# A change to a kernel

A Trainium2 kernel in raw Bass. Each change is traced through the code before it is run; then its result is given, and at the end why.

## The inputs

The reference program's inputs, by name, type and shape:

~~~text
L0_attn_x: float32 [16, 256, 128]
L0_attn_Wq: float32 [128, 128]
L0_attn_bq: float32 [128]
L0_attn_Wk: float32 [128, 128]
L0_attn_bk: float32 [128]
L0_attn_Wv: float32 [128, 128]
L0_attn_bv: float32 [128]
L0_attn_Wo: float32 [128, 128]
L0_attn_bo: float32 [128]
L0_ffn_gate_w: float32 [32, 128]
L0_ffn_gate_bias: float32 [32]
L0_ffn_expert_gate: float32 [32, 64, 128]
L0_ffn_expert_up: float32 [32, 64, 128]
L0_ffn_expert_down: float32 [32, 128, 64]
L0_ffn_shared_gate: float32 [128, 128]
L0_ffn_shared_up: float32 [128, 128]
L0_ffn_shared_down: float32 [128, 128]
~~~

## The kernel

This version passes the check below.

~~~python
import concourse.bass as bass
from concourse import mybir
from contextlib import ExitStack
TOKENS, DIM = 4096, 128
SEQ, HEADS, HEAD_DIM = 256, 16, 8
EXPERTS, INTER = 32, 64
EXPERT_GROUPS, TOP_K, TOP_GROUPS = 4, 8, 2
ROUTED_SCALING = 2.5
LN_EPS = 1e-5
GROUP = 512
GROUPS = TOKENS // GROUP
TILES = GROUP // 128
SEQS = GROUP // SEQ
CHUNK = 64
CHUNKS = SEQ // CHUNK
QUADS = HEADS // 4
BLOCKS = EXPERTS * INTER // 128 + 1
ROUTED = BLOCKS - 1
PIECES = 4
PIECE = ROUTED // PIECES
SLOTS = BLOCKS
LAG = 3
EARLY_LOWS = (0, 1, 2, 16)
OUT_SLOTS = (6, 7)
POOL_LOWS = (9, 10, 11)
VECTOR_LOWS = BLOCKS - len(POOL_LOWS)
CONST_COLS = {"ident": 128, "block": 128, "tri": 64, "ones": 16, "lower": 16, "head": 4}
def attention_moe_kernel(nc, xT_d, x_d, attn_w_d, attn_cols_d, bo_d, gate_bias_d,
                         up_d, down_d, const_d, out_d):
    F32, F32R = mybir.dt.float32, mybir.dt.float32r
    ALU = mybir.AluOpType
    ACT = mybir.ActivationFunctionType
    AX = mybir.AxisListType
    ctx = ExitStack()
    with ctx:
        def sb(name, shape, dt=F32):
            return ctx.enter_context(nc.sbuf_tensor(name, shape, dt))
        def sem(name):
            return ctx.enter_context(nc.semaphore(name))
        const = sb("const", [128, sum(CONST_COLS.values())])
        at, views = 0, {}
        for name, n in CONST_COLS.items():
            views[name] = const[:, at:at + n]
            at += n
        ident, block_mask, tri = views["ident"], views["block"], views["tri"]
        head_ones, lower, in_quad = views["ones"], views["lower"], views["head"]
        attn_w = sb("attn_w", [128, 4 * DIM + EXPERTS])
        wqT, wkT, wvT, woT = (attn_w[:, i * DIM:(i + 1) * DIM] for i in range(4))
        gate_wT = attn_w[:, 4 * DIM:4 * DIM + EXPERTS]
        attn_cols = sb("attn_cols", [128, 3])
        row_bias = sb("row_bias", [128, DIM])
        gate_bias = sb("gate_bias", [128, EXPERTS])
        bv_wide = sb("bv_wide", [128, 128])
        gate_hi = sb("gate_hi", [128, BLOCKS * 128], F32R)
        gate_lo = sb("gate_lo", [128, BLOCKS * 128], F32R)
        up_hi = sb("up_hi", [128, BLOCKS * 128], F32R)
        up_lo = sb("up_lo", [128, BLOCKS * 128], F32R)
        down_hi = sb("down_hi", [128, BLOCKS * 128], F32R)
        down_lo = sb("down_lo", [128, BLOCKS * 128], F32R)
        neg_half = sb("neg_half", [128, TILES])
        xT = sb("xT", [128, GROUP])
        qT, kT = sb("qT", [128, GROUP]), sb("kT", [128, GROUP])
        k_sum = sb("k_sum", [128, GROUP])
        q_heads = sb("q_heads", [128, 4, GROUP])
        v_pair = sb("v_pair", [128, SEQS * CHUNKS * QUADS, 4, 16])
        v_tok = sb("v_tok", [128, TILES, DIM])
        k_tok = sb("k_tok", [128, TILES, DIM])
        kv_blocks = sb("kv_blocks", [128, SEQS, CHUNKS - 1, 128])
        probs = sb("probs", [128, SEQS, QUADS, CHUNKS, 2, CHUNK])
        inv_den = sb("inv_den", [128, TILES * HEADS])
        inv_wide = sb("inv_wide", [128, TILES * HEADS, HEAD_DIM])
        inv_denT = sb("inv_denT", [128, GROUP])
        attnT = sb("attnT", [128, GROUP])
        x_tok = sb("x_tok", [128, TILES, DIM])
        x_bias = sb("x_bias", [128, TILES, DIM])
        stats = sb("stats", [128, TILES, 6])
        mean_var = sb("mean_var", [128, TILES, 2])
        var1, rstd1 = sb("var1", [128, TILES]), sb("rstd1", [128, TILES])
        x1 = [sb(f"x1_{u}", [128, TILES, DIM]) for u in range(2)]
        x1T = sb("x1T", [128, GROUP])
        x1_hi = [sb(f"x1_hi{u}", [128, GROUP], F32R) for u in range(2)]
        x1_lo = [sb(f"x1_lo{u}", [128, GROUP], F32R) for u in range(2)]
        NE = TILES * EXPERTS
        NG = TILES * EXPERT_GROUPS
        choice = sb("choice", [128, NE])
        top_of_group = sb("top_of_group", [128, NG, 8])
        masked = sb("masked", [128, NE])
        own_score = sb("own_score", [128, NG])
        top_vals = sb("top_vals", [128, TILES, 8])
        replaced = sb("replaced", [128, NE])
        weight = sb("weight", [128, NE])
        weightT = sb("weightT", [EXPERTS, GROUP])
        weight_wide = sb("weight_wide", [128, 2 * PIECE, GROUP])
        units = [sb(f"units{i}", [128, GROUP]) for i in range(3)]
        hidden_hi = [sb(f"hidden_hi{i}", [128, GROUP], F32R) for i in range(3)]
        hidden_lo = [sb(f"hidden_lo{i}", [128, GROUP], F32R) for i in range(3)]
        yT = sb("yT", [128, GROUP])
        stats2 = sb("stats2", [128, TILES, 6])
        mean_var2 = sb("mean_var2", [128, TILES, 2])
        var2, rstd2 = sb("var2", [128, TILES]), sb("rstd2", [128, TILES])
        neg_mean2, shift2 = sb("neg_mean2", [128, TILES]), sb("shift2", [128, TILES])
        out_sb = sb("out_sb", [128, TILES, DIM])
        gate_raw = weight_wide[:, :, :].rearrange("p b t -> p (b t)")[:, 0:BLOCKS * 128]
        up_raw = sb("up_raw", [128, BLOCKS * 128])[:, :]
        down_raw = sb("down_raw", [128, BLOCKS * 128])[:, :]
        weight_d = nc.dram_tensor("weight_d", (2, EXPERTS, GROUP), F32).ap()
        banks = [ctx.enter_context(nc.psum_tensor(f"bank{i}", [128, 512], F32)) for i in range(8)]
        up_banks = banks[0:3]
        y_bank = banks[3]
        mid_banks = banks[4:6]
        work_bank = banks[6]
        o_bank = banks[7]
        seq_banks = (o_bank, work_bank)
        def score_bank(m, i):
            return (mid_banks + up_banks + [y_bank] + mid_banks)[i] if m == 0 else ([o_bank, work_bank] + mid_banks)[i % QUADS]
        def turn_bank(m):
            return work_bank if m == 0 else mid_banks[1]
        resid = mid_banks[0][:, :].rearrange("p (a c) -> p a c", a=TILES)
        route = mid_banks[0]
        exp_neg, score = route[:, 0:NE], route[:, NE:2 * NE]
        ahead = route[:, 2 * NE:3 * NE].rearrange("p (k t h) -> p k t h", t=2, h=EXPERT_GROUPS)
        group_score = route[:, 3 * NE:3 * NE + NG]
        group_rank = route[:, 3 * NE + NG:3 * NE + 2 * NG]
        weight_sum = route[:, 3 * NE + 2 * NG:3 * NE + 2 * NG + TILES]
        apart, const_loaded, zeroed, w_attn_loaded = (sem(n) for n in ("apart", "const_loaded", "zeroed", "w_attn_loaded"))
        gate_loaded, up_loaded, down_loaded, gate_split, up_split, down_split, setup_chain = (
            sem(n) for n in ("gate_loaded", "up_loaded", "down_loaded", "gate_split", "up_split", "down_split", "setup_chain"))
        bias_mm, bias_done, xT_loaded, q_proj = (sem(n) for n in ("bias_mm", "bias_done", "xT_loaded", "q_proj"))
        q_exp, k_proj, k_exp, q_masked = (sem(n) for n in ("q_exp", "k_proj", "k_exp", "q_masked"))
        v_proj, v_copied, v_spread, kT_turned = (sem(n) for n in ("v_proj", "v_copied", "v_spread", "kT_turned"))
        kT_copied, kv_ready, kv_odd_ready, kv_copied, k_scanned = (
            sem(n) for n in ("kT_copied", "kv_ready", "kv_odd_ready", "kv_copied", "k_scanned"))
        qk_sum_done, scores_ready, probs_done, o_ready = (sem(n) for n in ("qk_sum_done", "scores_ready", "probs_done", "o_ready"))
        den_ready, inv_done, inv_widened, inv_turned = (sem(n) for n in ("den_ready", "inv_done", "inv_widened", "inv_turned"))
        inv_copied, attn_done, proj_ready, x_tok_loaded = (sem(n) for n in ("inv_copied", "attn_done", "proj_ready", "x_tok_loaded"))
        x_bias_done, resid_done, ln_chain, var1_done = (sem(n) for n in ("x_bias_done", "resid_done", "ln_chain", "var1_done"))
        rstd1_done, x1_done, x1_turned, x1T_copied = (sem(n) for n in ("rstd1_done", "x1_done", "x1_turned", "x1T_copied"))
        x1_hi_done, x1_lo_done, gate_ready, gate_exp = (sem(n) for n in ("x1_hi_done", "x1_lo_done", "gate_ready", "gate_exp"))
        route_chain, weight_done, weight_turned, weightT_copied = (sem(n) for n in ("route_chain", "weight_done", "weight_turned", "weightT_copied"))
        weight_written, g_ready, u_ready, silu_done = (sem(n) for n in ("weight_written", "g_ready", "u_ready", "silu_done"))
        gated_done, hidden_done, down_done, y_copied = (sem(n) for n in ("gated_done", "hidden_done", "down_done", "y_copied"))
        hidden_hi_done, hidden_lo_done, pool_lo_done = (sem(n) for n in ("hidden_hi_done", "hidden_lo_done", "pool_lo_done"))
        y_turned, resid2_done, ln2_chain, var2_done = (sem(n) for n in ("y_turned", "resid2_done", "ln2_chain", "var2_done"))
        rstd2_done, neg_mean2_done, shift2_done = (sem(n) for n in ("rstd2_done", "neg_mean2_done", "shift2_done"))
        out_done, out_stored = (sem(n) for n in ("out_done", "out_stored"))
        wide_loaded = [sem(f"wide_loaded{p}") for p in range(PIECES)]
        def reached(count):
            return max(count, 0)
        def vector_lows(n):
            return n + 1 - sum(i <= n for i in POOL_LOWS)
        def schedule(slot):
            def steps(g, *slots, ffn=False, mid=False, front=False, tail=False):
                for n in slots:
                    slot(n, g, g % 2, ffn=ffn, mid=mid, front=front, tail=tail)
            steps(-2, *range(5, SLOTS), front=True)
            steps(-1, *range(7), mid=True)
            steps(-1, 5, 10, front=True)
            steps(-1, *range(7, 14), mid=True)
            steps(-1, 11, 12, 13, front=True)
            steps(0, 0, ffn=True)
            steps(-1, 14, front=True)
            steps(0, 1, ffn=True)
            steps(-1, 14, 16, mid=True)
            steps(-1, 15, 16, front=True)
            steps(0, 0, mid=True)
            steps(0, 2, ffn=True)
            steps(0, 1, 2, mid=True)
            steps(0, *range(3, SLOTS), ffn=True, mid=True, front=True)
            for g in range(1, GROUPS + 1):
                steps(g, *range(SLOTS), ffn=g < GROUPS, mid=g < GROUPS - 1, front=g < GROUPS - 2, tail=True)
        block = ctx.enter_context(nc.Block())
        @block.sync
        def _(sp):
            sp.dma_start(attn_w[:, :], attn_w_d).then_inc(w_attn_loaded, 16)
            sp.dma_start(attn_cols[:, :], attn_cols_d).then_inc(w_attn_loaded, 16)
            def slot(n, g, u, ffn, mid, front, tail):
                m, f = g + 1, g + 2
                if front and n == 5:
                    at = f * GROUP
                    sp.wait_ge(v_proj, reached(SEQS * f))
                    sp.sem_inc(apart, 1)
                    sp.dma_start(xT[:, :], xT_d[:, at:at + GROUP]).then_inc(xT_loaded, 16)
                if mid and m > 0 and n == 0:
                    load_rows(m)
                if g == -2 and n == 5:
                    sp.dma_start(const[:, :], const_d).then_inc(const_loaded, 16)
                    sp.dma_start(row_bias[:, :], bo_d.partition_broadcast(128)).then_inc(const_loaded, 16)
                    sp.dma_start(gate_bias[:, :], gate_bias_d.partition_broadcast(128)).then_inc(const_loaded, 16)
                    load_rows(0)
                    sp.dma_start(gate_raw, up_d[:, 0:BLOCKS * 128]).then_inc(gate_loaded, 16)
                    sp.dma_start(up_raw, up_d[:, BLOCKS * 128:2 * BLOCKS * 128]).then_inc(up_loaded, 16)
                    sp.dma_start(down_raw, down_d).then_inc(down_loaded, 16)
                if tail and n == 7:
                    t = g - 1
                    at = t * GROUP
                    sp.wait_ge(out_done, reached(2 * (t + 1)))
                    sp.sem_inc(apart, 1)
                    sp.dma_start(out_d[at:at + GROUP, :].rearrange("(a p) c -> p a c", p=128),
                                 out_sb[:, :, :]).then_inc(out_stored, 16)
                if ffn and n in (5, 9):
                    load_wide(2 + (n - 5) // 4, g, u)
                if mid and n == 14:
                    for p in range(PIECES):
                        sp.wait_ge(wide_loaded[p], reached(32 * m))
                        sp.sem_inc(apart, 1)
                    sp.wait_ge(weightT_copied, reached(m + 1))
                    sp.sem_inc(apart, 1)
                    sp.dma_start(weight_d[1 - u], weightT[:, :]).then_inc(weight_written, 16)
                if mid and n == 16:
                    for p in range(2):
                        load_wide(p, m, 1 - u)
            def load_rows(m):
                sp.wait_ge(x_bias_done, reached(m))
                sp.sem_inc(apart, 1)
                sp.dma_start(x_tok[:, :, :], x_d[m * GROUP:(m + 1) * GROUP, :].rearrange("(a p) c -> p a c", p=128)
                             ).then_inc(x_tok_loaded, 16)
            def load_wide(p, g, u):
                sp.wait_ge(weight_written, reached(16 * (g + 1)))
                sp.sem_inc(apart, 1)
                if g == 0:
                    sp.wait_ge(gate_split, 2)
                    sp.sem_inc(apart, 1)
                sp.wait_ge(hidden_done, reached(ROUTED * g + PIECE * (p - 1)))
                sp.sem_inc(apart, 1)
                src = weight_d[u].rearrange("(b e) t -> e b t", e=2)
                for e in range(2):
                    sp.dma_start(weight_wide[64 * e:64 * e + 64, PIECE * (p % 2):PIECE * (p % 2 + 1), :],
                                 src[e, PIECE * p:PIECE * (p + 1), :].partition_broadcast(64)
                                 ).then_inc(wide_loaded[p], 16)
            schedule(slot)
            sp.wait_ge(out_stored, 16 * GROUPS)
        @block.tensor
        def _(pe):
            def mm(out, lhsT, rhs, start=True, stop=True, **k):
                return nc.tensor.matmul(out, lhsT, rhs, start=start, stop=stop, **k)
            pe.wait_ge(w_attn_loaded, 32)
            pe.wait_ge(setup_chain, 1)
            mm(mid_banks[0][:, 0:DIM], bv_wide[:, :], woT).then_inc(bias_mm, 1)
            def up(n, g, u):
                if n == 0:
                    pe.wait_ge(x1_hi_done, reached(g + 1))
                    pe.wait_ge(x1_lo_done, reached(g + 1))
                if g == 0 and n == 0:
                    pe.wait_ge(gate_split, 2)
                    pe.wait_ge(up_split, 2)
                cols = slice(128 * n, 128 * n + 128)
                for k, hi, lo, ready in ((2 * n, gate_hi, gate_lo, g_ready), (2 * n + 1, up_hi, up_lo, u_ready)):
                    before = k - 3
                    if before < 0:
                        before = {0: 2 * BLOCKS - 1, 1: 2 * BLOCKS - 3, 2: 2 * BLOCKS - 2}[k]
                        base = BLOCKS * (g - 1)
                    else:
                        base = BLOCKS * g
                    if before % 2:
                        pe.wait_ge(gated_done, reached(base + before // 2 + 1))
                    else:
                        pe.wait_ge(silu_done, reached(base + before // 2 + 1))
                    out = up_banks[k % 3][:, :]
                    mm(out, hi[:, cols], x1_hi[u][:, :], stop=False)
                    mm(out, hi[:, cols], x1_lo[u][:, :], start=False, stop=False)
                    mm(out, lo[:, cols], x1_hi[u][:, :], start=False).then_inc(ready, 1)
            def down(n, g):
                if n in POOL_LOWS:
                    pe.wait_ge(pool_lo_done, reached(len(POOL_LOWS) * g + POOL_LOWS.index(n) + 1))
                else:
                    pe.wait_ge(hidden_lo_done, reached(VECTOR_LOWS * g + vector_lows(n)))
                if g == 0 and n == 0:
                    pe.wait_ge(down_split, 2)
                if n == 0:
                    pe.wait_ge(y_copied, reached(g))
                cols, h = slice(128 * n, 128 * n + 128), n % 3
                mm(y_bank[:, :], down_hi[:, cols], hidden_hi[h][:, :], start=n == 0, stop=False)
                mm(y_bank[:, :], down_hi[:, cols], hidden_lo[h][:, :], start=False, stop=False)
                mm(y_bank[:, :], down_lo[:, cols], hidden_hi[h][:, :], start=False, stop=n == BLOCKS - 1
                   ).then_inc(down_done, 1)
            def scores(m, b, quads):
                for c in range(CHUNKS):
                    t = slice(b * SEQ + c * CHUNK, b * SEQ + (c + 1) * CHUNK)
                    for half in range(2):
                        for q in quads:
                            rows = slice(32 * q, 32 * q + 32)
                            last = mm(score_bank(m, QUADS * b + q)[64 * half:64 * half + 64, 128 * c:128 * c + 128],
                                      kT[rows, t], q_heads[rows, half:4:2, t])
                            if c == CHUNKS - 1 and half == 1:
                                last.then_inc(scores_ready, 1)
            def between_chunks(m, b):
                if b == 0:
                    pe.wait_ge(k_exp, reached(m + 1))
                    pe.wait_ge(q_exp, reached(m + 1))
                    pe.wait_ge(kv_copied, reached(SEQS * (m + 1)))
                    if m > 0:
                        pe.wait_ge(probs_done, SEQS * QUADS * m + QUADS + 1)
                for c in range(CHUNKS - 1):
                    t = slice(b * SEQ + (c + 1) * CHUNK, (b + 1) * SEQ)
                    mm(o_bank[:, t], kv_blocks[:, b, c, :], qT[:, t], start=c == 0, stop=False,
                       skip_group_check=True)
            def within_chunks(m, b):
                pe.wait_ge(probs_done, reached(SEQS * QUADS * m + QUADS * (b + 1)))
                pe.wait_ge(v_spread, reached(SEQS * m + b + 1))
                for c in range(CHUNKS):
                    t = slice(b * SEQ + c * CHUNK, b * SEQ + (c + 1) * CHUNK)
                    for pair in range(2):
                        for q in range(QUADS):
                            v = v_pair[:, (b * CHUNKS + 2 * (c % 2) + c // 2) * QUADS + q, 2 * pair:2 * pair + 2, :]
                            last = mm(o_bank[32 * q:32 * q + 32, t], v, probs[:, b, q, c, pair, :],
                                      start=False, stop=pair == 1, skip_group_check=True)
                if b == SEQS - 1:
                    last.then_inc(o_ready, 1)
            def slot(n, g, u, ffn, mid, front, tail):
                m, f = g + 1, g + 2
                if tail and n == 0:
                    down(BLOCKS - LAG, g - 1)
                if ffn:
                    up(n, g, u)
                if tail and 0 < n < LAG:
                    down(BLOCKS - LAG + n, g - 1)
                if mid and n == 10:
                    pe.wait_ge(x1T_copied, reached(m + 1))
                    pe.wait_ge(x1_done, reached(m + 1))
                    for i in range(TILES):
                        last = mm(mid_banks[0][:, EXPERTS * i:EXPERTS * (i + 1)],
                                  x1T[:, 128 * i:128 * i + 128], gate_wT)
                    last.then_inc(gate_ready, 1)
                if ffn and n >= LAG:
                    down(n - LAG, g)
                if tail and n == 3:
                    t = g - 1
                    pe.wait_ge(kv_copied, reached(SEQS * min(t + 3, GROUPS)))
                    pe.wait_ge(y_copied, reached(t + 1))
                    if mid:
                        pe.wait_ge(probs_done, SEQS * QUADS * m + QUADS + 2)
                    for i in range(TILES):
                        last = nc.tensor.transpose(work_bank[:, 128 * i:128 * i + 128],
                                                   yT[:, 128 * i:128 * i + 128], ident)
                    last.then_inc(y_turned, 1)
                if mid and n == 0:
                    pe.wait_ge(qk_sum_done, reached(m + 1))
                    if m == 0:
                        pe.wait_ge(kv_copied, SEQS)
                    else:
                        pe.wait_ge(probs_done, reached(SEQS * QUADS * m + 2))
                    for i in range(TILES):
                        last = mm(work_bank[:, HEADS * i:HEADS * i + HEADS],
                                  k_sum[:, 128 * i:128 * i + 128], head_ones)
                    last.then_inc(den_ready, 1)
                if mid and n == 1:
                    if m == 0:
                        pe.wait_ge(probs_done, 2)
                        scores(m, 1, (2, 3))
                    else:
                        pe.wait_ge(probs_done, SEQS * QUADS * m + QUADS)
                        pe.wait_ge(inv_done, m + 1)
                        scores(m, 1, range(QUADS))
                if mid and n == 2:
                    between_chunks(m, 0)
                    within_chunks(m, 0)
                if mid and n == 3:
                    between_chunks(m, 1)
                if mid and n == (3 if m == 0 else 4):
                    pe.wait_ge(inv_widened, reached(m + 1))
                    if m > 0:
                        pe.wait_ge(probs_done, reached(SEQS * QUADS * (m + 1)))
                    for i in range(TILES):
                        wide = inv_wide[:, HEADS * i:HEADS * (i + 1), :].rearrange("p h d -> p (h d)")
                        last = nc.tensor.transpose(turn_bank(m)[:, 128 * i:128 * i + 128], wide, ident)
                    last.then_inc(inv_turned, 1)
                if mid and n == 3:
                    within_chunks(m, 1)
                if mid and n == 6:
                    pe.wait_ge(attn_done, reached(m + 1))
                    for i in range(TILES):
                        last = mm(mid_banks[0][:, 128 * i:128 * i + 128], attnT[:, 128 * i:128 * i + 128], woT)
                    last.then_inc(proj_ready, 1)
                if mid and n == 9:
                    pe.wait_ge(x1_done, reached(m + 1))
                    pe.wait_ge(inv_copied, reached(m + 1))
                    for i in range(TILES):
                        last = nc.tensor.transpose(mid_banks[1][:, 128 * i:128 * i + 128],
                                                   x1[1 - u][:, i, :], ident)
                    last.then_inc(x1_turned, 1)
                if front and n == 10:
                    pe.wait_ge(attn_done, reached(f))
                    pe.wait_ge(xT_loaded, reached(16 * (f + 1)))
                    mm(o_bank[:, :], wkT, xT[:, :]).then_inc(k_proj, 1)
                    pe.wait_ge(resid2_done, reached(f - 1))
                    pe.wait_ge(kv_copied, reached(SEQS * f))
                    if f == 1:
                        pe.wait_ge(inv_copied, 1)
                    mm(work_bank[:, :], wqT, xT[:, :]).then_inc(q_proj, 1)
                if front and n == 11:
                    for b in range(SEQS):
                        if b == 0:
                            pe.wait_ge(k_exp, reached(f + 1))
                        else:
                            pe.wait_ge(q_exp, reached(f + 1))
                        for i in range(2):
                            t = slice(SEQ * b + 128 * i, SEQ * b + 128 * i + 128)
                            last = mm(seq_banks[b][:, 128 * i:128 * i + 128], xT[:, t], wvT)
                        last.then_inc(v_proj, 1)
                if front and n == 13:
                    if g == -2:
                        pe.wait_ge(const_loaded, 48)
                    for b in range(SEQS):
                        pe.wait_ge(v_copied, reached(SEQS * f + b + 1))
                        pe.sem_inc(apart, 1)
                        for i in range(2):
                            t = slice(SEQ * b + 128 * i, SEQ * b + 128 * i + 128)
                            last = nc.tensor.transpose(seq_banks[b][:, SEQ + 128 * i:SEQ + 128 * i + 128], kT[:, t], ident)
                        last.then_inc(kT_turned, 1)
                if mid and n == 14:
                    pe.wait_ge(weight_done, reached(m + 1))
                    pe.wait_ge(x1_hi_done, reached(m + 1))
                    for i in range(TILES):
                        last = nc.tensor.transpose(mid_banks[1][0:EXPERTS, 128 * i:128 * i + 128],
                                                   weight[:, EXPERTS * i:EXPERTS * (i + 1)], ident)
                    last.then_inc(weight_turned, 1)
                if front and n == 14:
                    pe.wait_ge(v_copied, reached(SEQS * (f + 1)))
                    pe.wait_ge(kT_copied, reached(SEQS * (f + 1)))
                    for b, c in ((0, 0), (0, 1), (0, 2), (1, 1), (1, 0), (1, 2)):
                        rows, i = slice(64 * (c % 2), 64 * (c % 2) + 64), 2 * b + c // 2
                        at = 128 * b if c % 2 else SEQ * b + 64 * c
                        last = mm(seq_banks[c % 2][:, at:at + 128], k_tok[rows, i, :], v_tok[rows, i, :])
                        if (b, c) in ((1, 1), (1, 2)):
                            last.then_inc(kv_ready if c == 2 else kv_odd_ready, 1)
                if front and n == 16:
                    if f == 0:
                        pe.wait_ge(bias_done, 1)
                    else:
                        pe.wait_ge(kv_copied, SEQS * (f + 1))
                        pe.wait_ge(weightT_copied, f)
                    pe.wait_ge(k_exp, reached(f + 1))
                    pe.wait_ge(q_masked, reached(f + 1))
                    scores(f, 0, range(QUADS))
                    if f == 0:
                        scores(f, 1, (0, 1))
            schedule(slot)
        @block.scalar
        def _(act):
            act.wait_ge(w_attn_loaded, 32)
            def masked_queries(f, *heads):
                act.wait_ge(q_exp, reached(f + 1))
                act.wait_ge(const_loaded, 48)
                for j in heads:
                    last = nc.scalar.activation(q_heads[:, j, :], qT[:, :], ACT.Copy, scale=in_quad[:, j:j + 1])
                if 3 in heads:
                    last.then_inc(q_masked, 1)
            def high_part(n, g):
                if n == 0:
                    act.wait_ge(gated_done, reached(BLOCKS * g + 1))
                else:
                    act.wait_ge(hidden_done, reached(ROUTED * g + n))
                act.wait_ge(down_done, reached(BLOCKS * g + (n - 2 if n >= 3 else {0: -1, 1: 0, 2: -2}[n])))
                nc.scalar.activation(hidden_hi[n % 3][:, :], units[n % 3][:, :], ACT.Copy
                                     ).then_inc(hidden_hi_done, 1)
            def slot(n, g, u, ffn, mid, front, tail):
                m, f = g + 1, g + 2
                if tail and n == 3:
                    t = g - 1
                    act.wait_ge(down_done, reached(BLOCKS * (t + 1)))
                    act.wait_ge(y_turned, reached(t))
                    nc.scalar.activation(yT[:, :], y_bank[:, :], ACT.Copy).then_inc(y_copied, 1)
                if ffn:
                    act.wait_ge(g_ready, reached(BLOCKS * g + n + 1))
                    before = n - 3 if n >= 3 else {0: 15, 1: 16, 2: 14}[n]
                    in_group = g if n >= 3 else g - 1
                    if before in POOL_LOWS:
                        act.wait_ge(pool_lo_done, reached(len(POOL_LOWS) * in_group + POOL_LOWS.index(before) + 1))
                    else:
                        act.wait_ge(hidden_lo_done, reached(VECTOR_LOWS * in_group + vector_lows(before)))
                    nc.scalar.activation(units[n % 3][:, :], up_banks[2 * n % 3][:, :], ACT.Silu
                                         ).then_inc(silu_done, 1)
                if mid and n == 2:
                    act.wait_ge(inv_done, reached(m + 1))
                    act.wait_ge(inv_turned, reached(m))
                    nc.scalar.activation(inv_wide[:, :, :], inv_den[:, :].unsqueeze(2).to_broadcast(
                        [128, TILES * HEADS, HEAD_DIM]), ACT.Copy).then_inc(inv_widened, 1)
                if mid and n == 4:
                    act.wait_ge(inv_turned, reached(m + 1))
                    act.wait_ge(attn_done, reached(m))
                    nc.scalar.activation(inv_denT[:, :], turn_bank(m)[:, :], ACT.Copy).then_inc(inv_copied, 1)
                if mid and n == 9:
                    act.wait_ge(x1_turned, reached(m + 1))
                    act.wait_ge(gate_ready, reached(m))
                    act.wait_ge(x1_lo_done, reached(m))
                    nc.scalar.activation(x1T[:, :], mid_banks[1][:, :], ACT.Copy).then_inc(x1T_copied, 1)
                    act.wait_ge(u_ready, reached(BLOCKS * (m - 1) + 1))
                    nc.scalar.activation(x1_hi[1 - u][:, :], mid_banks[1][:, :], ACT.Copy
                                         ).then_inc(x1_hi_done, 1)
                if mid and n == 10:
                    act.wait_ge(gate_ready, reached(m + 1))
                    act.wait_ge(weight_done, reached(m))
                    nc.scalar.activation(exp_neg, route[:, 0:NE], ACT.Exp, scale=-1.0
                                         ).then_inc(gate_exp, 1)
                if front and n == 10:
                    act.wait_ge(k_proj, reached(f + 1))
                    act.wait_ge(o_ready, reached(f))
                    act.wait_ge(kT_turned, reached(SEQS * f))
                    act.wait_ge(k_scanned, reached(SEQS * f))
                    nc.scalar.activation(kT[:, :], o_bank[:, :], ACT.Exp, bias=attn_cols[:, 1:2]).then_inc(k_exp, 1)
                    act.wait_ge(q_proj, reached(f + 1))
                    act.wait_ge(qk_sum_done, reached(f))
                    nc.scalar.activation(qT[:, :], work_bank[:, :], ACT.Exp, bias=attn_cols[:, 0:1]
                                         ).then_inc(q_exp, 1)
                if front and n in (11, 12):
                    b = n - 11
                    act.wait_ge(v_proj, reached(SEQS * f + b + 1))
                    if b == 0:
                        act.wait_ge(kv_ready, reached(f))
                        act.wait_ge(kv_odd_ready, reached(f))
                    nc.scalar.activation(v_tok[:, 2 * b:2 * b + 2, :].rearrange("p i c -> p (i c)"),
                                         seq_banks[b][:, 0:SEQ], ACT.Copy).then_inc(v_copied, 1)
                if front and f != 1 and n in (12, 13):
                    masked_queries(f, 2 * (n - 12), 2 * (n - 12) + 1)
                if front and n == 13:
                    for b in range(SEQS):
                        act.wait_ge(kT_turned, reached(SEQS * f + b + 1))
                        nc.scalar.activation(k_tok[:, 2 * b:2 * b + 2, :].rearrange("p i c -> p (i c)"),
                                             seq_banks[b][:, SEQ:2 * SEQ], ACT.Copy).then_inc(kT_copied, 1)
                if front and f == 1 and n == 13:
                    masked_queries(f, 0, 1, 2, 3)
                if front and n >= 15:
                    b = n - 15
                    if b == 0:
                        act.wait_ge(zeroed, 1)
                        act.wait_ge(o_ready, reached(f))
                    act.wait_ge(v_copied, reached(SEQS * f + b + 1))
                    for half in range(2):
                        for odd in range(2):
                            rows, dims = slice(64 * half, 64 * half + 64), slice(HEAD_DIM * half, HEAD_DIM * (half + 1))
                            first = (b * CHUNKS + 2 * odd) * QUADS
                            last = nc.scalar.activation(
                                v_pair[rows, first:first + 2 * QUADS, 0:4:3, dims],
                                v_tok[64 * odd:64 * odd + 64, 2 * b:2 * b + 2, :].rearrange(
                                    "p i (q j d) -> p (i q) j d", j=2, d=16)[:, :, :, dims], ACT.Copy)
                    last.then_inc(v_spread, 1)
                if mid and n == 14:
                    act.wait_ge(weight_turned, reached(m + 1))
                    act.wait_ge(weight_written, reached(16 * m))
                    nc.scalar.activation(weightT[:, :], mid_banks[1][0:EXPERTS, :], ACT.Copy
                                         ).then_inc(weightT_copied, 1)
                if tail and n == 0:
                    high_part(BLOCKS - 1, g - 1)
                if ffn and n >= 1:
                    high_part(n - 1, g)
                if tail and n in OUT_SLOTS:
                    t = g - 1
                    act.wait_ge(shift2_done, reached(t + 1))
                    half = TILES // 2
                    for i in range(half * (n - OUT_SLOTS[0]), half * (n - OUT_SLOTS[0] + 1)):
                        last = nc.scalar.activation(out_sb[:, i, :], out_sb[:, i, :], ACT.Identity,
                                                    scale=rstd2[:, i:i + 1], bias=shift2[:, i:i + 1])
                    last.then_inc(out_done, 1)
                if g == -2 and n == 16:
                    act.wait_ge(gate_loaded, 16)
                    nc.scalar.activation(gate_hi[:, :], gate_raw, ACT.Copy).then_inc(gate_split, 1)
                if g == -1 and mid and n == 0:
                    act.wait_ge(up_loaded, 16)
                    nc.scalar.activation(up_hi[:, :], up_raw, ACT.Copy).then_inc(up_split, 1)
                if g == -1 and mid and n == 1:
                    act.wait_ge(down_loaded, 16)
                    nc.scalar.activation(down_hi[:, :], down_raw, ACT.Copy).then_inc(down_split, 1)
            schedule(slot)
        @block.vector
        def _(dve):
            V = nc.vector
            dve.wait_ge(w_attn_loaded, 32)
            V.tensor_copy(bv_wide[:, :], attn_cols[:, 2:3].to_broadcast([128, 128])).then_inc(setup_chain, 1)
            V.memset(neg_half[:, :], -0.5).then_inc(setup_chain, 1)
            dve.sem_inc(resid2_done, 1)
            dve.wait_ge(const_loaded, 48)
            dve.wait_ge(bias_mm, 1)
            V.tensor_tensor(row_bias[:, :], mid_banks[0][:, 0:DIM], row_bias[:, :], ALU.add
                            ).then_inc(bias_done, 1)
            def low_part(n, g):
                dve.wait_ge(hidden_hi_done, reached(BLOCKS * g + n + 1))
                V.tensor_tensor(hidden_lo[n % 3][:, :], units[n % 3][:, :],
                                hidden_hi[n % 3][:, :].bitcast(F32), ALU.subtract).then_inc(hidden_lo_done, 1)
            def masked_probs(m, pair):
                for i in (2 * pair, 2 * pair + 1):
                    b, q = divmod(i, QUADS)
                    dve.wait_ge(scores_ready, reached(SEQS * QUADS * m + i + 1))
                    if i == 0:
                        dve.wait_ge(o_ready, reached(m))
                    V.tensor_tensor(probs[:, b, q, :, :, :].rearrange("p c j s -> p (c j) s"),
                                    score_bank(m, i)[:, :].rearrange("p (c s) -> p c s", s=CHUNK),
                                    tri.unsqueeze(1).to_broadcast([128, 2 * CHUNKS, CHUNK]), ALU.mult
                                    ).then_inc(probs_done, 1)
            NORM_LINKS = 2
            def norm_stats(rows, st, mv, var, chain, base, done):
                for i in range(TILES):
                    last = V.bn_stats(st[:, i, :], rows[:, i, :])
                last.then_inc(chain, 1)
                dve.wait_ge(chain, reached(base + 1))
                dve.sem_inc(apart, 1)
                for i in range(TILES):
                    last = V.bn_aggr(mv[:, i, :], st[:, i, :])
                last.then_inc(chain, 1)
                dve.wait_ge(chain, reached(base + NORM_LINKS))
                V.tensor_scalar(var[:, :], mv[:, :, 1], LN_EPS, None, ALU.add).then_inc(done, 1)
            def normalise(dst, rows, mv, rstd, done):
                for i in range(TILES):
                    last = V.tensor_scalar(dst[:, i, :], rows[:, i, :], mv[:, i, 0:1], rstd[:, i:i + 1],
                                           ALU.subtract, ALU.mult)
                last.then_inc(done, 1)
            ROUTE_LINKS = 15
            def by_tile(a):
                return a.rearrange("p (a e) -> p a e", a=TILES)
            def by_group(a):
                return a.rearrange("p (k e) -> p k e", k=NG)
            def linked(ins, m, number):
                ins.then_inc(route_chain, 1)
                dve.wait_ge(route_chain, reached(ROUTE_LINKS * m + number))
                dve.sem_inc(apart, 1)
            def expert_scores(m):
                dve.wait_ge(gate_exp, reached(m + 1))
                linked(V.tensor_scalar(exp_neg, exp_neg, 1.0, None, ALU.add), m, 1)
                linked(V.reciprocal(score, exp_neg), m, 2)
                linked(V.tensor_tensor(by_tile(choice[:, :]), by_tile(score),
                                       gate_bias[:, :].unsqueeze(1).to_broadcast([128, TILES, EXPERTS]), ALU.add), m, 3)
            def group_tops(m):
                for k in range(NG):
                    last = V.max(top_of_group[:, k, :], by_group(choice[:, :])[:, k, :])
                linked(last, m, 4)
            def masked_experts(m):
                V.tensor_reduce(group_score, top_of_group[:, :, 0:2], AX.X, ALU.add)
                linked(V.tensor_reduce(own_score[:, :], top_of_group[:, :, 0:2], AX.X, ALU.add), m, 5)
                own = own_score[:, :].unsqueeze(2).to_broadcast([128, NG, EXPERT_GROUPS])
                other = group_score.rearrange("p (a h) -> p a h", a=TILES).unsqueeze(2).to_broadcast(
                    [128, TILES, EXPERT_GROUPS, EXPERT_GROUPS])
                own4 = own.rearrange("p (a h) k -> p a h k", a=TILES)
                four = lambda a: a.rearrange("p (a h) k -> p a h k", a=TILES)
                greater, equal = ahead[:, :, 0, :], ahead[:, :, 1, :]
                V.tensor_tensor(four(greater), other, own4, ALU.is_gt)
                linked(V.tensor_tensor(four(equal), other, own4, ALU.is_equal), m, 6)
                linked(V.tensor_tensor(four(equal), four(equal),
                                       lower.rearrange("p (h k) -> p h k", k=EXPERT_GROUPS).unsqueeze(1).to_broadcast(
                                           [128, TILES, EXPERT_GROUPS, EXPERT_GROUPS]), ALU.mult), m, 7)
                linked(V.tensor_reduce(group_rank, ahead[:, :, :, :].rearrange("p k t h -> p k (t h)"),
                                       AX.X, ALU.add), m, 8)
                linked(V.scalar_tensor_tensor(
                    by_group(masked[:, :]), group_rank.unsqueeze(2).to_broadcast([128, NG, EXPERTS // EXPERT_GROUPS]),
                    float(TOP_GROUPS), by_group(choice[:, :]), ALU.is_lt, ALU.mult), m, 9)
            def expert_weights(m):
                for i in range(TILES):
                    last = V.max(top_vals[:, i, :], by_tile(masked[:, :])[:, i, :])
                linked(last, m, 10)
                for i in range(TILES):
                    last = V.match_replace(out=by_tile(replaced[:, :])[:, i, :], in_to_replace=top_vals[:, i, :],
                                           in_values=by_tile(masked[:, :])[:, i, :], imm_value=-3.0e38)
                linked(last, m, 11)
                dve.wait_ge(weight_turned, reached(m))
                linked(V.scalar_tensor_tensor(weight[:, :], replaced[:, :], -2.0e38, score, ALU.is_lt, ALU.mult), m, 12)
                linked(V.tensor_reduce(weight_sum, by_tile(weight[:, :]), AX.X, ALU.add), m, 13)
                linked(V.tensor_scalar(weight_sum, weight_sum, 1e-20, 1.0 / ROUTED_SCALING,
                                       ALU.add, ALU.mult), m, 14)
                linked(V.reciprocal(weight_sum, weight_sum), m, 15)
                V.tensor_tensor(by_tile(weight[:, :]), by_tile(weight[:, :]),
                                weight_sum.unsqueeze(2).to_broadcast([128, TILES, EXPERTS]), ALU.mult
                                ).then_inc(weight_done, 1)
            def masked_states(f):
                dve.wait_ge(o_ready, reached(f))
                dve.wait_ge(kv_odd_ready, reached(f + 1))
                V.tensor_tensor(kv_blocks[:, :, 1, :],
                                seq_banks[1][:, 0:SEQS * 128].rearrange("p (b d) -> p b d", d=128),
                                block_mask.unsqueeze(1).to_broadcast([128, SEQS, 128]), ALU.mult
                                ).then_inc(kv_copied, 1)
                dve.wait_ge(kv_ready, reached(f + 1))
                V.tensor_tensor(kv_blocks[:, :, 0:3:2, :],
                                seq_banks[0][:, :].rearrange("p (b c d) -> p b c d", b=SEQS, d=128),
                                block_mask.unsqueeze(1).unsqueeze(1).to_broadcast([128, SEQS, 2, 128]), ALU.mult
                                ).then_inc(kv_copied, 1)
            def k_totals(f):
                dve.wait_ge(k_exp, reached(f + 1))
                dve.wait_ge(den_ready, reached(f))
                for b in range(SEQS):
                    k = kT[:, b * SEQ:(b + 1) * SEQ]
                    V.tensor_tensor_scan(k_sum[:, b * SEQ:(b + 1) * SEQ], k, k, 0.0, ALU.add, ALU.bypass
                                         ).then_inc(k_scanned, 1)
            def low_parts(n, g, ffn, tail):
                if tail and n == 0:
                    low_part(BLOCKS - 1, g - 1)
                if ffn and n >= 1 and n - 1 not in POOL_LOWS:
                    low_part(n - 1, g)
            def slot(n, g, u, ffn, mid, front, tail):
                m, f = g + 1, g + 2
                if ffn and g == 0 and n == 0:
                    masked_states(1)
                if ffn:
                    dve.wait_ge(u_ready, reached(BLOCKS * g + n + 1))
                    dve.wait_ge(silu_done, reached(BLOCKS * g + n + 1))
                    V.tensor_tensor(units[n % 3][:, :], up_banks[(2 * n + 1) % 3][:, :], units[n % 3][:, :], ALU.mult
                                    ).then_inc(gated_done, 1)
                if n in EARLY_LOWS:
                    low_parts(n, g, ffn, tail)
                if mid and n < 3:
                    masked_probs(m, 1 + n)
                if mid and n == 0:
                    dve.wait_ge(den_ready, reached(m + 1))
                    dve.wait_ge(inv_widened, reached(m))
                    V.reciprocal(inv_den[:, :], work_bank[:, 0:TILES * HEADS]).then_inc(inv_done, 1)
                if tail and n == 3:
                    t = g - 1
                    dve.wait_ge(y_turned, reached(t + 1))
                    dve.wait_ge(out_stored, reached(16 * t))
                    V.tensor_tensor(out_sb[:, :, :].rearrange("p a c -> p (a c)"), work_bank[:, :],
                                    x1[1 - u][:, :, :].rearrange("p a c -> p (a c)"), ALU.add
                                    ).then_inc(resid2_done, 1)
                    dve.wait_ge(resid2_done, reached(t + 2))
                    dve.wait_ge(rstd2_done, reached(t))
                    dve.wait_ge(shift2_done, reached(t))
                    norm_stats(out_sb, stats2, mean_var2, var2, ln2_chain, NORM_LINKS * t, var2_done)
                    V.tensor_scalar(neg_mean2[:, :], mean_var2[:, :, 0], -1.0, None, ALU.mult).then_inc(neg_mean2_done, 1)
                if mid and n == 5:
                    dve.wait_ge(o_ready, reached(m + 1))
                    dve.wait_ge(inv_copied, reached(m + 1))
                    dve.wait_ge(proj_ready, reached(m))
                    V.tensor_tensor(attnT[:, :], o_bank[:, :], inv_denT[:, :], ALU.mult).then_inc(attn_done, 1)
                if mid and n == 6:
                    dve.wait_ge(proj_ready, reached(m + 1))
                    dve.wait_ge(x_bias_done, reached(m + 1))
                    V.tensor_tensor(mid_banks[0][:, :], mid_banks[0][:, :],
                                    x_bias[:, :, :].rearrange("p a c -> p (a c)"), ALU.add
                                    ).then_inc(resid_done, 1)
                    dve.wait_ge(resid_done, reached(m + 1))
                    dve.wait_ge(rstd1_done, reached(m))
                    norm_stats(resid, stats, mean_var, var1, ln_chain, NORM_LINKS * m, var1_done)
                if mid and n == 7:
                    dve.wait_ge(rstd1_done, reached(m + 1))
                    dve.wait_ge(resid2_done, reached(m))
                    normalise(x1[1 - u], resid, mean_var, rstd1, x1_done)
                if front and f != 1 and n == 14:
                    k_totals(f)
                if m == 0 and mid and n == 8:
                    k_totals(1)
                if front and f != 1 and n == 15:
                    masked_states(f)
                if front and n == 16:
                    masked_probs(f, 0)
                if mid and n == 10:
                    expert_scores(m)
                    group_tops(m)
                if mid and n == 11:
                    masked_experts(m)
                if mid and n == 12:
                    expert_weights(m)
                if n not in EARLY_LOWS:
                    low_parts(n, g, ffn, tail)
            schedule(slot)
        @block.gpsimd
        def _(pool):
            G = nc.gpsimd
            G.memset(v_pair[:, :, :, :], 0.0).then_inc(zeroed, 1)
            def rows_and_bias(m):
                pool.wait_ge(x_tok_loaded, reached(16 * (m + 1)))
                pool.wait_ge(resid_done, reached(m))
                pool.wait_ge(bias_done, 1)
                G.tensor_tensor(x_bias[:, :, :], x_tok[:, :, :],
                                row_bias[:, :].unsqueeze(1).to_broadcast([128, TILES, DIM]), ALU.add
                                ).then_inc(x_bias_done, 1)
            def q_times_totals(f):
                pool.wait_ge(k_scanned, reached(SEQS * (f + 1)))
                pool.wait_ge(q_exp, reached(f + 1))
                G.tensor_tensor(k_sum[:, :], k_sum[:, :], qT[:, :], ALU.mult).then_inc(qk_sum_done, 1)
            def slot(n, g, u, ffn, mid, front, tail):
                m, f = g + 1, g + 2
                if ffn and n >= 1:
                    if (n - 1) % PIECE == 0:
                        pool.wait_ge(wide_loaded[(n - 1) // PIECE], reached(32 * (g + 1)))
                    pool.wait_ge(gated_done, reached(BLOCKS * g + n + 1))
                    G.tensor_tensor(units[n % 3][:, :], units[n % 3][:, :],
                                    weight_wide[:, (n - 1) % (2 * PIECE), :], ALU.mult
                                    ).then_inc(hidden_done, 1)
                if mid and m > 0 and n == 3:
                    rows_and_bias(m)
                if tail and n == 3:
                    t = g - 1
                    pool.wait_ge(var2_done, reached(t + 1))
                    pool.wait_ge(out_done, reached(2 * t))
                    G.tensor_tensor(rstd2[:, :], var2[:, :], neg_half[:, :], ALU.pow).then_inc(rstd2_done, 1)
                if tail and n == 4:
                    t = g - 1
                    pool.wait_ge(rstd2_done, reached(t + 1))
                    pool.wait_ge(neg_mean2_done, reached(t + 1))
                    G.tensor_tensor(shift2[:, :], neg_mean2[:, :], rstd2[:, :], ALU.mult).then_inc(shift2_done, 1)
                if mid and n == 6:
                    pool.wait_ge(setup_chain, 2)
                    pool.wait_ge(var1_done, reached(m + 1))
                    pool.wait_ge(x1_done, reached(m))
                    G.tensor_tensor(rstd1[:, :], var1[:, :], neg_half[:, :], ALU.pow).then_inc(rstd1_done, 1)
                if mid and n == 9:
                    pool.wait_ge(x1T_copied, reached(m + 1))
                    pool.wait_ge(x1_hi_done, reached(m + 1))
                    pool.wait_ge(u_ready, reached(BLOCKS * (m - 1) + 1))
                    G.tensor_tensor(x1_lo[1 - u][:, :], x1T[:, :], x1_hi[1 - u][:, :].bitcast(F32), ALU.subtract
                                    ).then_inc(x1_lo_done, 1)
                if front and f != 1 and n == 15:
                    q_times_totals(f)
                if mid and m == 0 and n == 10:
                    q_times_totals(1)
                if ffn and n - 1 in POOL_LOWS:
                    pool.wait_ge(hidden_hi_done, reached(BLOCKS * g + n))
                    b = (n - 1) % 3
                    G.tensor_tensor(hidden_lo[b][:, :], units[b][:, :], hidden_hi[b][:, :].bitcast(F32), ALU.subtract
                                    ).then_inc(pool_lo_done, 1)
                if g == -2 and n == 16:
                    rows_and_bias(0)
                    pool.wait_ge(gate_split, 1)
                    G.tensor_tensor(gate_lo[:, :], gate_raw, gate_hi[:, :].bitcast(F32), ALU.subtract
                                    ).then_inc(gate_split, 1)
                if g == -1 and mid and n == 0:
                    pool.wait_ge(up_split, 1)
                    G.tensor_tensor(up_lo[:, :], up_raw, up_hi[:, :].bitcast(F32), ALU.subtract
                                    ).then_inc(up_split, 1)
                if g == -1 and mid and n == 10:
                    pool.wait_ge(down_split, 1)
                    G.tensor_tensor(down_lo[:, :], down_raw, down_hi[:, :].bitcast(F32), ALU.subtract
                                    ).then_inc(down_split, 1)
            schedule(slot)
def _constants():
    import numpy as np
    p = np.arange(128)[:, None]
    head = p // HEAD_DIM
    parts = {
        "ident": p == np.arange(128)[None, :],
        "block": head == np.arange(128)[None, :] // HEAD_DIM,
        "tri": p % CHUNK <= np.arange(CHUNK)[None, :],
        "ones": head == np.arange(HEADS)[None, :],
        "lower": (np.arange(16)[None, :] % 4 < np.arange(16)[None, :] // 4) & (p >= 0),
        "head": head % 4 == np.arange(4)[None, :],
    }
    return np.concatenate([parts[n] for n in CONST_COLS], axis=1).astype(np.float32)
def kernel(**inputs):
    import numpy as np
    import concourse.bacc as bacc
    from concourse.bass_utils import run_bass_kernel_spmd
    a = {k: np.asarray(v) for k, v in inputs.items()}
    x = a["L0_attn_x"].reshape(TOKENS, DIM)
    def up_layout(routed, shared):
        return np.concatenate([shared, routed.reshape(EXPERTS * INTER, DIM)], axis=0).T
    def down_layout(routed, shared):
        rows = np.concatenate([shared.T, routed.transpose(0, 2, 1).reshape(EXPERTS * INTER, DIM)], axis=0)
        return rows.reshape(BLOCKS, 128, DIM).transpose(1, 0, 2).reshape(128, BLOCKS * DIM)
    arrays = {
        "xT_in": x.T,
        "x_in": x,
        "attn_w_in": np.concatenate([a["L0_attn_Wq"].T, a["L0_attn_Wk"].T, a["L0_attn_Wv"].T, a["L0_attn_Wo"].T,
                                     a["L0_ffn_gate_w"].T], axis=1),
        "attn_cols_in": np.stack([a["L0_attn_bq"], a["L0_attn_bk"], a["L0_attn_bv"]], axis=1),
        "bo_in": a["L0_attn_bo"],
        "gate_bias_in": a["L0_ffn_gate_bias"],
        "up_in": np.concatenate([up_layout(a["L0_ffn_expert_gate"], a["L0_ffn_shared_gate"]),
                                 up_layout(a["L0_ffn_expert_up"], a["L0_ffn_shared_up"])], axis=1),
        "down_in": down_layout(a["L0_ffn_expert_down"], a["L0_ffn_shared_down"]),
        "const_in": _constants(),
    }
    arrays = {k: np.ascontiguousarray(v) for k, v in arrays.items()}
    nc = bacc.Bacc("TRN2", target_bir_lowering=False, num_devices=1)
    F32 = mybir.dt.float32
    args = [nc.dram_tensor(k, v.shape, F32, kind="ExternalInput").ap() for k, v in arrays.items()]
    out = nc.dram_tensor("out_dram", (TOKENS, DIM), F32, kind="ExternalOutput").ap()
    attention_moe_kernel(nc, *args, out)
    r = run_bass_kernel_spmd(nc, [arrays], core_ids=[0])
    return r.results[0]["out_dram"].reshape(TOKENS // SEQ, SEQ, DIM)
~~~

## The check

Each version is built for the chip and then run in the instruction-level simulator with its race detector on. The run must end, and the outputs must be finite and agree with the reference within bounds. A version can fail by a data race, a semaphore race, a deadlock, NaN or inf, wrong values, a read of memory that it has not written, or a refusal by the build. The simulator fills memory that was never written with NaN and refuses most reads of bytes that still belong to an earlier tile. The race detector takes semaphore waits and drains, with what follows from them, as order. Queue order serves between TensorE's matmuls and transposes, except in the row-tile case below; on another engine it does not order a compute instruction's write after an earlier compute instruction's read, whatever the distance. It also counts as data races, when nothing orders them, two engines on one PSUM bank and 32-partition quadrant, reads included; two matmuls from different row tiles of one tiling mode into one bank and quadrant; and two Pool instructions in which different Q7 cores both read or both write the same 16 partitions, the cores being counted from each operand's start partition. A wait on an engine's compute instruction covers its earlier compute instructions. Most reads of SBUF or PSUM bytes last written under another tensor's name are refused, padding included.

## Change 1, to the kernel above

~~~diff
--- before.py
+++ after.py
@@ -429,6 +429,7 @@
                     else:
                         pe.wait_ge(kv_copied, SEQS * (f + 1))
                         pe.wait_ge(weightT_copied, f)
+                        pe.wait_ge(k_scanned, SEQS * (f + 1))
                     pe.wait_ge(k_exp, reached(f + 1))
                     pe.wait_ge(q_masked, reached(f + 1))
                     scores(f, 0, range(QUADS))
@@ -675,7 +676,7 @@
                 dve.wait_ge(den_ready, reached(f))
                 for b in range(SEQS):
                     k = kT[:, b * SEQ:(b + 1) * SEQ]
-                    V.tensor_tensor_scan(k_sum[:, b * SEQ:(b + 1) * SEQ], k, k, 0.0, ALU.add, ALU.bypass
+                    V.tensor_tensor_scan(k_sum[:, b * SEQ:(b + 1) * SEQ], k, route[:, 0:SEQ], 0.0, ALU.add, ALU.bypass
                                          ).then_inc(k_scanned, 1)
             def low_parts(n, g, ffn, tail):
                 if tail and n == 0:
~~~

### Trace

1. Hunk one adds `pe.wait_ge(k_scanned, SEQS * (f + 1))` on the tensor queue, in the `else` branch (f > 0) at front n == 16, before `scores(f, 0, ...)`. Hunk two changes the third operand of `tensor_tensor_scan` in `k_totals` from `k` (SBUF kT) to `route[:, 0:SEQ]`, which is `mid_banks[0]`, bank 4, columns 0 to 255, 128 partitions. Count and target of `k_scanned` increments are unchanged.

2. Operand legality: `k` is [128, 256] fp32 in SBUF and `route[:, 0:256]` is [128, 256] fp32 in PSUM. The Trainium skill's PSUM page allows a VectorE instruction at most one tensor input from PSUM, and there is exactly one here. Both start at partition 0. The output goes to SBUF. The shape and engine are legal, so the build has no visible ground for refusal.

3. Values: `ALU.add, ALU.bypass` with initial 0.0. The old second operand was `k` itself and did not enter the sum under bypass. The new one should not either, so k_sum values should stay right. The instruction still names and reads the operand, so its bytes and ordering matter.

4. Does the new wait on PE deadlock? `k_scanned` rises by 2 per f. For f = 1 the wait is for 4; DVE runs `k_totals(1)` at m == 0, n == 8 after `k_exp` 2 and `den_ready` 1. PE reaches `steps(-1, 15, 16, front=True)` after its mid n = 14 and 16 steps, while DVE's n = 8 comes from `steps(-1, *range(7, 14), mid=True)`, which precedes them. For f = 5 the wait is for 12; DVE issues `k_totals(5)` at n == 14 on `k_exp` 6 and `den_ready` 5, both from earlier slots. The last, f = 7, needs 16 and gets it the same way. No cycle forms.

5. First trip, f = 0: DVE at g = -2, n = 14 waits `k_exp` 1 and `den_ready` 0, then reads bank 4 columns 0 to 255. Who has written them? PE's opening `mm(mid_banks[0][:, 0:DIM], bv_wide[:, :], woT)` writes columns 0 to 127, ordered by DVE's earlier `bias_mm` wait. For columns 128 to 255, the next bank 4 writer is `scores(0, 0, ...)`, q = 0, through `score_bank(0, 0) = mid_banks[0]`, at PE n = 16. PE reaches that only after the k, q and v projections, the kT transposes, `kT_copied` 2 and `q_masked` 1. DVE has been idle since the `row_bias` add and starts the scan once `k_exp` reaches 1. The scan therefore meets columns 128 to 255 that no instruction has written.

6. Could the scores come first or be ordered after this scan? The f = 0 branch has `pe.wait_ge(bias_done, 1)`; the new wait is in the `else`. `bias_done` comes from a DVE instruction before the scan. `k_exp`, `q_masked`, `v_copied` and `kT_copied` are ACT increments, and ACT's `k_scanned` wait at f = 0 is for 0. Nothing orders PE's write of bank 4 after DVE's read. This is a second fault, a PSUM race, met at PE's n = 16, later than the scan's first read.

7. Trip f = 1: the scan follows `normalise(..., x1_done)` on DVE. PE's gate matmuls at mid n == 10 write `mid_banks[0][:, 0:128]` after `x1T_copied` 1 and `x1_done` 1. Neither covers a scan issued after the increment, so this is another unordered pair in bank 4. It is not closed by hunk one, which guards only the later n = 16.

8. Middle trip, f = 4 (g = 2, m = 3): the gate matmuls and `gate_exp` precede DVE's routing chain, and ACT's next bank 4 access is Exp at the next n = 10. The next PE writer of bank 4 is `scores(4, 0)` with q = 2, which now waits `k_scanned` 10. That trip closes, and columns 0 to 255 were written long before. The last trip, f = 7, matches it.

9. Weighing: the earliest event is the f = 0 scan reading 128 unwritten PSUM columns. The unordered bank 4 accesses at f = 0 and f = 1 come after it. The remaining doubt is whether a bypassed operand's bytes count as read; if they were ignored only for the unwritten check, the data race would be the first fault. The forecast is failure by the read of never-written PSUM, with the race as runner-up.

Verdict before the run: it reads memory that it has not written, or goes out of bounds (chance of passing: 3 in 100).

### Result

The version read memory that it had not written, or went out of bounds.

~~~text
RuntimeError: Attempt to read data for psum tensor bank4 (id: 5) accessed memory that's partially uninitialized
~~~

## Trying a fix

Step 5 found this fault: `bank4` is `mid_banks[0]`, partially uninitialized because columns 128 to 255 precede any write. The repair tried here reads a written column and orders bank 4's next writers, which steps 6 and 7 name, after the scan. Column 0, broadcast, serves every trip.

~~~diff
--- before.py
+++ after.py
@@ -316,4 +316,6 @@
                     down(BLOCKS - LAG + n, g - 1)
                 if mid and n == 10:
+                    if m == 0:
+                        pe.wait_ge(k_scanned, 2 * SEQS)
                     pe.wait_ge(x1T_copied, reached(m + 1))
                     pe.wait_ge(x1_done, reached(m + 1))
@@ -430,5 +432,5 @@
                         pe.wait_ge(kv_copied, SEQS * (f + 1))
                         pe.wait_ge(weightT_copied, f)
-                        pe.wait_ge(k_scanned, SEQS * (f + 1))
+                    pe.wait_ge(k_scanned, SEQS * (f + 1))
                     pe.wait_ge(k_exp, reached(f + 1))
                     pe.wait_ge(q_masked, reached(f + 1))
@@ -677,5 +679,6 @@
                 for b in range(SEQS):
                     k = kT[:, b * SEQ:(b + 1) * SEQ]
-                    V.tensor_tensor_scan(k_sum[:, b * SEQ:(b + 1) * SEQ], k, route[:, 0:SEQ], 0.0, ALU.add, ALU.bypass
+                    V.tensor_tensor_scan(k_sum[:, b * SEQ:(b + 1) * SEQ], k,
+                                         route[:, 0:1].to_broadcast([128, SEQ]), 0.0, ALU.add, ALU.bypass
                                          ).then_inc(k_scanned, 1)
             def low_parts(n, g, ffn, tail):
~~~

Column 0 is written by the `bias_mm` matmul, which DVE has awaited, and later by the projection and routing. The scan wait now also guards `scores(0, 0, ...)`, and a wait for 4 guards the m = 0 gate matmuls. DVE reaches that count at n == 8 on `k_exp` 2 and `den_ready` 1, both supplied earlier, so no cycle forms. The remaining risk is a zero-step PSUM operand in the scan; it seems small. Chance of passing: 88 in 100.

The patched version passed the check.

The pass confirms that column 0 is written before each scan, and that the two waits on PE close without a deadlock; the version was not run on a chip. The patch cures the fault and keeps the PSUM operand, though as one broadcast column instead of 256. It gives up overlap of the scan with `scores(0, 0, ...)` and with the m = 0 gate matmuls. No run tested either wait alone.

## Why change 1 failed

The rule comes from the stated check and the message: an operand's bytes count as read even though `ALU.bypass` follows. Before the change both tensor operands were kT, which ACT writes before `k_exp`, so that wait covered everything the scan read.

On a chip the unwritten columns would hold 0.0 or an earlier kernel's data, as the Trainium skill's PSUM page says. Whether bypass discards them there is not run. The missing order against later TensorE writes to bank 4 is a separate hazard: on that page, overlap in one bank and quadrant raises `PSUM_COLLISION`. Whether the accesses would overlap in time is not run.

The trace in hindsight. Step 5 decided it, and its count of columns holds. The result settles the doubt left in step 9: a bypassed operand's bytes count as read for the unwritten check. Steps 6 and 7 named unordered bank 4 pairs at f = 0 and f = 1; the run stopped on another fault, so no message shows them. The patched version orders both pairs with `k_scanned`, for 2 before `scores(0, 0, ...)` and for 4 before the gate matmuls. Its pass also bears out, in the simulator, step 3's reading that the second operand stays out of the sum, and step 8's closing of f = 4.

To carry over. When an operand that the operation ignores is pointed at other memory, count which of its bytes have been written before the first trip's read. If that memory is a PSUM bank, also check that each access by another engine to the same bank and quadrant, a read included, is ordered before or after the new read, by a direct wait or through a chain of waits.
